# Modulated transformer layer: pooled-key attention and top-4 routed feed-forward part

A Trainium2 kernel in raw Bass, and a series of changes to it. Each change is traced through the code, then its result is given.

The kernel keeps all 32 token tiles of 128 rows in the SBUF buffer `x`. A prologue loads tables and weights, splits weight pieces into high and low F32R parts, computes the first-norm statistics `st` and `rs1`, and makes pooled keys. Each compute engine then runs `body(0, True, False)`, a loop over the entries 1 to 15 and `body(B, False, True)`, so that attention of entry b runs beside the routed feed-forward part of entry b - 1. TensorE writes its products to the banks of `ps`, ScalarE and VectorE evacuate them, GpSimd does sums and normalisation, and the sync queue moves gates, rows and results. Counting semaphores in `S` order the accesses between the engines, and many of those on one engine that depend on each other.

## The inputs

The reference program's inputs, by name, type and shape:

~~~text
L0_attn_x: float32 [16, 256, 256]
L0_attn_Wq_sem: float32 [256, 512]
L0_attn_Wk_sem: float32 [256, 128]
L0_attn_Wq_geo: float32 [256, 512]
L0_attn_Wk_geo: float32 [256, 128]
L0_attn_Wv: float32 [256, 256]
L0_attn_Wo: float32 [1024, 256]
L0_attn_logit_scale: float32 [16]
L0_ffn_w_router: float32 [256, 128]
L0_ffn_w_gate: float32 [256, 1024]
L0_ffn_w_up: float32 [256, 1024]
L0_ffn_w_down: float32 [128, 256]
L0_ffn_amplitudes: float32 [128, 8, 2]
L0_ffn_expert_scale: float32 [128]
L0_ffn_shared_w_gate: float32 [256, 256]
L0_ffn_shared_w_up: float32 [256, 256]
L0_ffn_shared_w_down: float32 [256, 256]
L0_c: float32 [16, 256]
L0_wmod: float32 [256, 1536]
~~~

## The kernel

This version passes the check below. Parts that the changes do not touch are left out, as marked.

~~~python
from contextlib import ExitStack
import concourse.bass as bass
from concourse import mybir
ALU = mybir.AluOpType
ACT = mybir.ActivationFunctionType
F32 = mybir.dt.float32
F32R = mybir.dt.float32r
BF16 = mybir.dt.bfloat16
X = mybir.AxisListType.X
P = 128
B, T, D = 16, 256, 256
NT = B * T // P
H, HKV, DH = 16, 4, 64
NP = 2
NK = P + NP
QC, KC, VC = H * DH, HKV * DH, HKV * DH
QKV = QC + KC + VC
NE, NB = 128, 8
NCH = 5
LN_EPS, EPS = 1e-5, 1e-8
HIDE = -float(2 ** 30)
TAKEN = -3.0e38
C_ID = 0
# ... lines 24 to 27 left out
C_COSL = C_SIN0 + 32
C_SINL = C_COSL + 32
C_POOL0 = C_SINL + 32
C_POOL1 = C_POOL0 + 4
C_SEL = C_POOL1 + 4
NTAB = C_SEL + P
A0, A1, A2, A3, AO, FM, FR = 0, 1, 2, 3, 4, 5, 6
def build(nc, x_in, wq_sem, wk_sem, wq_geo, wk_geo, wv, wo, logit_scale, w_router, w_gate, w_up,
          w_down, amplitudes, expert_scale, sw_gate, sw_up, sw_down, c_in, wmod, table, mask_in, out):
    gates_dram = nc.dram_tensor("gates", [B, 2, D], F32, kind="Internal").ap()
    rows_dram = nc.dram_tensor("rows", [3, B, D], F32, kind="Internal").ap()
    vw_dram = nc.dram_tensor("vw", [B, NP, H, D], F32, kind="Internal").ap()
    with ExitStack() as ctx:
        def sb(name, shape, dt=F32):
            return ctx.enter_context(nc.sbuf_tensor(name, shape, dt))
        def sem(name):
            return ctx.enter_context(nc.semaphore(name))
        ps = ctx.enter_context(nc.psum_tensor("ps", [P, 8, 512], F32))
        tab = sb("tab", [P, NTAB])
        ident = tab[:, C_ID:C_ID + P]
        pool0, pool1 = tab[:, C_POOL0:C_POOL0 + 4], tab[:, C_POOL1:C_POOL1 + 4]
        x = sb("x", [P, NT, D])
        st = sb("st", [P, NT, 2])
        rs1 = sb("rs1", [P, NT])
        modT = sb("modT", [P, B, 8])
        wqkv_h = sb("wqkv_h", [P, 2, QKV], F32R)
        wqkv_l = sb("wqkv_l", [P, 2, QKV], F32R)
# ... lines 55 to 65 left out
        mask16 = sb("mask16", [P, 3, NK], BF16)
        mhalf = sb("mhalf", [P, NT])
        early = sb("early", [P, 2560])
        probs = early[:, 0:H * NK].rearrange("p (h k) -> p h k", k=NK)
# ... lines 70 to 76 left out
        mod_a = sb("mod_a", [P, 4])
        mod_f = sb("mod_f", [P, 4])
        xh = sb("xh", [P, D])
        hf = sb("hf", [P, 2, P])
# ... lines 81 to 99 left out
        th = [stage[0][:, 256 * i:256 * i + 256] for i in range(2)]
        act_g = [stage[0][:, 512 + 256 * i:768 + 256 * i] for i in range(2)]
        acc = stage[1][:, 0:256]
        mixed = [stage[1][:, 256 + 128 * i:384 + 128 * i] for i in range(2)]
        xh2 = stage[1][:, 512:768]
        hf2 = stage[1][:, 768:1024].rearrange("p (h n) -> p h n", h=2)
        prod = sb("prod", [P, 4, 256])
        shared = [sb(f"shared{u}", [P, 256]) for u in range(2)]
        bst = sb("bst", [P, 6])
        beat = sb("beat", [P, 2])
        leps = sb("leps", [P, 1])
        mv = sb("mv", [P, 2])
        veps = sb("veps", [P, 1])
        rs2 = sb("rs2", [P, 1])
        fh = [sb(f"fh{u}", [P, 2, P], F32R) for u in range(2)]
        fl = [sb(f"fl{u}", [P, 2, P], F32R) for u in range(2)]
        lg = sb("lg", [P, NE])
        top8 = sb("top8", [P, 8])
        take = sb("take", [P, 8])
        nm = sb("nm", [P, 1])
        rest = sb("rest", [P, NE])
        ex = sb("ex", [P, NE])
# ... lines 122 to 125 left out
        coef = sb("coef", [P, NE])
        coefT = sb("coefT", [P, P])
        w8 = [sb(f"w8_{u}", [P, NB]) for u in range(2)]
        mT_h = sb("mT_h", [P, 3, P], F32R)
        mT_l = sb("mT_l", [P, 3, P], F32R)
        updf = sb("updf", [P, D])
        c_row = early[0:B, 0:768].rearrange("p (a d) -> p a d", a=3)
        modrow = early[0:B, 768:768 + 6 * D]
        cT = sb("cT", [P, 2, B])
        bst4 = sb("bst4", [P, 4, 6])
        mv4 = sb("mv4", [P, 4, 2])
        lsc = sb("lsc", [P, 2, H])
        amp = sb("amp", [P, NB, 2])
        ampp = sb("ampp", [P, NB])
        amps = sb("amps", [P, 4])
        mask_f = upd[:].rearrange("p a d -> p (a d)")[:, 0:3 * NK]
        mod_p = [sb(f"mod_p{i}", [P, 4]) for i in range(2)]
        xh0 = [early[:, 1024 * i:1024 * i + 256] for i in range(2)]
        xh1 = [early[:, 1024 * i + 256:1024 * i + 512] for i in range(2)]
        kr0 = [early[:, 1024 * i + 512:1024 * i + 768] for i in range(2)]
# ... lines 146 to 157 left out
        vrow = stage[1][0:B, 0:768].rearrange("p (r n) -> p r n", r=3)
        s127 = stage[1][0:B, 768:768 + NP * H].rearrange("p (k h) -> p k h", k=NP)
        sm127 = stage[1][0:B, 832:832 + 6 * H].rearrange("p (k h) -> p k h", k=6)
        rT = prod[:].rearrange("p a n -> p (a n)")[:, 0:8 * 48].rearrange("p (j r b) -> p j r b", j=8, r=3)
        vws = early[0:NP * B, 0:2048].rearrange("p (h n) -> p h n", n=D)
        rows_sb = updf[0:48, :]
        names = """tab_ld mask_ld c_ld mod_ld small_ld stage_ld0 stage_ld1 x_ld0 x_ld1 x_ld2 x_ld3
        silu_t silu_a silu_row cT_ps cT_copied mod_ps modrow_done gate_fix modT_ps modT_done gates_st
        lsc_exp lsc_done amp_d mix_done mask_done const_done q_scaled piece_hi piece_lo
        bn1 aggr1 stats_done rs_var rs_done
        a_xh a_ps a_hf a_hi a_lo a_kps a_ksem a_km a_krot a_kp_ps a_kp a_hp
        hp_hi hp_lo z_v_ps z_v_copied z_q_ps z_kp_ps z_chain z_exp z_row_ps z_rT z_rT_hi
        z_rT_lo z_vT_ps z_vT z_vT_hi z_vT_lo z_rows_ps z_rows z_rows_st z_vw_ps z_vw z_vw_st z_zero
        gate_a_ld gate_f_ld vw_ld row_ld
        mod_a_ready xh_ready hT_ps hf_ready h_hi h_lo kv_ps q_ps v_hi q_sem v_lo k_m q_m k_rot q_rot
        kT_ps qT_ps kp_hi kT_hi kT_lo qT_hi qT_lo s_ps nmax_ready exp_done rinv_ready p_ready
        pT_ps pT_hi pT_lo o_ps oT_hi_r oT_lo_r pp_ps ppT_ready row_ps y_ps upd_ready x_mid
        f_bn f_var f_veps f_rs f_xh f_mod f_hT_ps f_hf f_hi f_lo l_ps lg_ready top_ready nm_ready take_ready
        rest_ready ex_ready coef_ready den_ready rcp_ready rn_ready cT2_ps cT2_ready w_ps w8_ready
        gu_ps th_ready ag_ready chunk_done mix_sum mixed_ready m_ps mT_hi_r mT_lo_r d_ps updf_ready x_done
        out_st""".split()
        S = {n: sem(n) for n in names}
        block = ctx.enter_context(nc.Block())
        def d_rows(ap):
            return ap.rearrange("(h p) n -> p h n", p=P)
        def halves(stg):
            return stg[:].rearrange("p (h n) -> p h n", h=2)
        wo_rows = wo.rearrange("(t s j e) n -> s t e j n", t=2, s=2, j=JH_)
        PIECES = ["m0", "m1", "m2", "kv", "qs", "qg", "o0", "o1", "rd", "g0", "u0", "g1", "u1", "sh"]
        SPLIT = PIECES[3:]
        LOADS = {"kv": 3, "o0": 2, "o1": 2, "rd": 3, "sh": 2}
        def loads_to(i):
            return 16 * sum(LOADS.get(p, 1) for p in PIECES[i % 2:i + 1:2])
# ... lines 191 to 226 left out
        def _(sp):
# ... lines 228 to 288 left out
            def load_entry(b):
                sp.dma_start(gate_a[:], gates_dram[b, 0:1, :].to_broadcast([P, D])).then_inc(S["gate_a_ld"], 16)
                sp.dma_start(vwb[:], vw_dram[b].rearrange("k h n -> (k h) n")).then_inc(S["vw_ld"], 16)
                sp.dma_start(rowb[:], rows_dram[:, b, :]).then_inc(S["row_ld"], 16)
            def load_gate_f(f):
                sp.dma_start(gate_f[:], gates_dram[f, 1:2, :].to_broadcast([P, D])).then_inc(S["gate_f_ld"], 16)
            def store(f):
                for u in range(2):
                    sp.wait_ge(S["x_done"], 2 * f + u + 2)
                    sp.dma_start(out[f, P * u:P * u + P, :], x[:, 2 * f + u, :]).then_inc(S["out_st"], 16)
            load_entry(0)
            load_gate_f(0)
            with sp.Fori(1, B) as b:
                sp.wait_ge(S["x_mid"], b)
                load_entry(b)
                store(b - 1)
                load_gate_f(b)
            store(B - 1)
            sp.wait_ge(S["out_st"], 16 * NT)
        @block.gpsimd
        def _(gp):
            gp.memset(leps[:], LN_EPS)
            gp.memset(mhalf[:], -0.5).then_inc(S["const_done"], 1)
            for i, name in enumerate(SPLIT):
                gp.wait_ge(S["piece_hi"], i + 1)
                views = split_views(name, stage[(i + 3) % 2])
                for k, (src, hi, lo) in enumerate(views):
                    ins = gp.tensor_tensor(lo, src, hi.bitcast(F32), ALU.subtract)
                    if k == len(views) - 1:
                        ins.then_inc(S["piece_lo"], 1)
                if name == "kv":
                    gp.wait_ge(S["stats_done"], NT // 4)
                    gp.wait_ge(S["const_done"], 1)
                    gp.tensor_scalar(rs1[:], st[:, :, 1], LN_EPS, None, ALU.add).then_inc(S["rs_var"], 1)
                    gp.wait_ge(S["rs_var"], 1)
                    gp.tensor_tensor(rs1[:], rs1[:], mhalf[:], ALU.pow).then_inc(S["rs_done"], 1)
            def keys_and_queries(b):
                gp.wait_ge(S["k_m"], b + 1)
                gp.tensor_tensor(qk[:, H:, 32:64], rot1[:, H:], rot2[:, H:], ALU.add).then_inc(S["k_rot"], 1)
                gp.wait_ge(S["q_m"], b + 1)
                gp.tensor_tensor(qk[:, 0:H, 32:64], rot1[:, 0:H], rot2[:, 0:H], ALU.add).then_inc(S["q_rot"], 1)
            def normalise(b, t):
                gp.wait_ge(S["rinv_ready"], 2 * b + t + 1)
                scale = rinv[:, t, :].unsqueeze(2)
                gp.tensor_tensor(pp[:, :, 8 * t:8 * t + 8].rearrange("p k h -> p h k"),
                                 probs[:, 8 * t:8 * t + 8, P:NK], scale.to_broadcast([P, 8, NP]), ALU.mult)
                gp.tensor_tensor(probs[:, 8 * t:8 * t + 8, 0:P], probs[:, 8 * t:8 * t + 8, 0:P],
                                 scale.to_broadcast([P, 8, P]), ALU.mult).then_inc(S["p_ready"], 1)
            def ln2(n):
                gp.wait_ge(S["f_var"], n + 1)
                gp.tensor_tensor(veps[:], mv[:, 1:2], leps[:], ALU.add).then_inc(S["f_veps"], 1)
                gp.wait_ge(S["f_veps"], n + 1)
                gp.tensor_tensor(rs2[:], veps[:], mhalf[:, 0:1], ALU.pow).then_inc(S["f_rs"], 1)
            def mix_sum(n, k):
                gp.wait_ge(S["chunk_done"], NCH * n + k + 1 + 2)
                if k == 1:
                    return
                if k == 2:
                    gp.tensor_tensor(acc, prod[:, 0, :], prod[:, 1, :], ALU.add).then_inc(S["mix_sum"], 1)
                else:
                    gp.wait_ge(S["mix_sum"], 3 * n + k - 2)
                    gp.tensor_tensor(acc, acc, prod[:, k - 1, :], ALU.add).then_inc(S["mix_sum"], 1)
                if k == 4:
                    gp.wait_ge(S["mix_sum"], 3 * n + 3)
                    gp.tensor_tensor(mixed_of(n), acc[:, 0:128], acc[:, 128:256], ALU.add
                                     ).then_inc(S["mixed_ready"], 1)
            cur = [0]
            def mixed_of(n):
                return mixed[cur[0]]
            def chunk_sums(n, u, k):
                cur[0] = u
                mix_sum(n, k)
            def body(b, attn, ffn):
                f = b - 1
                if ffn:
                    ln2(2 * f + 1)
                if attn:
                    keys_and_queries(b)
                if attn:
                    normalise(b, 0)
                if ffn:
                    for k in range(1, 5):
                        chunk_sums(2 * f, 0, k)
                if attn:
                    normalise(b, 1)
                if attn:
                    ln2(2 * b)
                if ffn:
                    for k in range(1, 5):
                        chunk_sums(2 * f + 1, 1, k)
            body(0, True, False)
            with gp.Fori(1, B) as b:
                body(b, True, True)
            body(B, False, True)
        @block.tensor
        def _(pe):
            def mm3(out_, lh, ll, rh, rl, start, stop, **kw):
                pe.matmul(out_, lh, rh, start=start, stop=False, **kw)
                pe.matmul(out_, lh, rl, start=False, stop=False, **kw)
                return pe.matmul(out_, ll, rh, start=False, stop=stop, **kw)
# ... lines 389 to 406 left out
            pe.wait_ge(S["piece_lo"], 1)
            with pe.Fori(0, B // 2) as i:
                for p in range(2):
                    pe.wait_ge(S["a_xh"], 2 * i + p + 1)
# ... lines 411 to 478 left out
            def to_features(b):
                pe.wait_ge(S["xh_ready"], b + 1)
                for h in range(2):
                    ins = pe.transpose(ps[:, A3, P * h:P * h + P], xh[:, P * h:P * h + P], ident)
                ins.then_inc(S["hT_ps"], 1)
            def project(b):
                pe.wait_ge(S["h_lo"], b + 1)
                for bank, lo, n in ((A2, QC, KC + VC), (A0, 0, 512), (A1, 512, 512)):
                    for h in range(2):
                        ins = mm3(ps[:, bank, 0:n], hh[:, h, :], hl[:, h, :], wqkv_h[:, h, lo:lo + n],
                                  wqkv_l[:, h, lo:lo + n], h == 0, h == 1)
                    if bank == A2:
                        ins.then_inc(S["kv_ps"], 1)
                ins.then_inc(S["q_ps"], 1)
            def keys_T(b):
                pe.wait_ge(S["v_lo"], b + 1)
                pe.wait_ge(S["k_rot"], b + 1)
                for t in range(2):
                    ins = pe.transpose(ps[:, A2, P * t:P * t + P], qk[:, H + 2 * t:H + 2 * t + 2, :], ident)
                ins.then_inc(S["kT_ps"], 1)
            def queries_T(b):
                pe.wait_ge(S["q_rot"], b + 1)
                for t in range(2):
                    for j in range(4):
                        p = 8 * t + 2 * j
                        ins = pe.transpose(ps[:, A0 + t, P * j:P * j + P], qk[:, p:p + 2, :], ident)
                    ins.then_inc(S["qT_ps"], 1)
# ... lines 506 to 532 left out
            def values(b, t):
                if t:
                    pe.wait_ge(S["oT_lo_r"], 2 * b + 1)
                for s in range(2):
                    pe.wait_ge(S["pT_lo"], 4 * b + 2 * t + s + 1)
                    ins = mm3(ps[:, AO, :], v_h[:, t, s, :], v_l[:, t, s, :], pT_h[:, s, :], pT_l[:, s, :],
                              s == 0, s == 1)
                ins.then_inc(S["o_ps"], 1)
            def pooled_T(b):
                pe.wait_ge(S["p_ready"], 2 * b + 2)
                pe.transpose(ps[0:NP * H, A2, 0:P], pp[:].rearrange("p k h -> p (k h)"), ident
                             ).then_inc(S["pp_ps"], 1)
            def first_tile(b):
                pe.wait_ge(S["row_ld"], 16 * b + 16)
                pe.wait_ge(S["pT_lo"], 4 * b + 4)
                pe.matmul(ps[:, A3, 0:D], tab[0:3, C_SEL:C_SEL + P], rowb[:], start=True, stop=True
                          ).then_inc(S["row_ps"], 1)
# ... lines 550 to 567 left out
            def f_logits(n, u):
                pe.wait_ge(S["f_lo"], n + 1)
                for h in range(2):
                    ins = mm3(ps[:, FM, 256:384], fh[u][:, h, :], fl[u][:, h, :], wr_h[:, h, :], wr_l[:, h, :],
                              h == 0, h == 1)
                ins.then_inc(S["l_ps"], 1)
            def f_coefT(n):
                pe.wait_ge(S["coef_ready"], n + 1)
                pe.transpose(ps[:, FM, 384:512], coef[:], ident).then_inc(S["cT2_ps"], 1)
            def f_weights(n):
                pe.wait_ge(S["cT2_ready"], n + 1)
                pe.matmul(ps[:, FM, 0:NB], coefT[:], mix[:], start=True, stop=True).then_inc(S["w_ps"], 1)
            def f_chunk(n, u, k):
                bank = FR + (k + u) % 2
# ... lines 582 to 588 left out
            def f_inner_T(n, u):
                pe.wait_ge(S["mixed_ready"], n + 1)
                if isinstance(n, int) and n == NT - 1:
                    pe.wait_ge(S["x_done"], NT)
                else:
                    pe.wait_ge(S["w8_ready"], n + 2)
# ... lines 595 to 598 left out
            def f_down(n):
                pe.wait_ge(S["mT_lo_r"], n + 1)
                for k in range(3):
                    ins = mm3(ps[:, FM, 0:D], mT_h[:, k, :], mT_l[:, k, :], wd_h[:, k, :], wd_l[:, k, :],
                              k == 0, k == 2)
                ins.then_inc(S["d_ps"], 1)
# ... lines 605 to 675 left out
        def _(act):
# ... lines 677 to 680 left out
            for n in range(3):
                act.wait_ge(S["mod_ps"], n + 1)
                act.copy(modrow[:, 512 * n:512 * n + 512], ps[0:B, n, :]).then_inc(S["mod_ld"], 1)
            def split(i):
                name = SPLIT[i]
# ... lines 686 to 690 left out
                for k, (src, hi, lo) in enumerate(views):
                    ins = act.copy(hi, src)
                    if k == len(views) - 1:
                        ins.then_inc(S["piece_hi"], 1)
            for i in range(5):
                split(i)
            def first_half_keys(i):
# ... lines 698 to 703 left out
                for p in range(2):
                    act.wait_ge(S["a_kps"], 2 * i + p + 1)
                    act.copy(kr0[p].rearrange("p (g e) -> p g e", e=DH)[:, :, 0:32],
                             ps[:, 2 + p, 0:KC].rearrange("p (g e) -> p g e", e=DH)[:, :, 0:32]
                             ).then_inc(S["a_ksem"], 1)
            with act.Fori(0, B // 2) as i:
                first_half_keys(i)
            for i in range(5, len(SPLIT)):
# ... lines 712 to 714 left out
            def hidden(b):
                act.wait_ge(S["hT_ps"], b + 1)
                for h in range(2):
                    ins = act.activation(hf[:, h, :], ps[:, A3, P * h:P * h + P], ACT.Identity,
                                         bias=mod_a[:, 2 + h:3 + h], scale=mod_a[:, h:h + 1])
                ins.then_inc(S["hf_ready"], 1)
            def semantic(b):
                act.wait_ge(S["kv_ps"], b + 1)
                act.copy(qk[:, H:, 0:32], ps[:, A2, 0:KC].rearrange("p (g e) -> p g e", e=DH)[:, :, 0:32])
                v4 = ps[:, A2, KC:KC + VC].rearrange("p (t s e) -> p t s e", t=2, s=2)
                act.copy(v_h[:, :, 0, 0:64], v4[:, :, 0, :])
                act.copy(v_h[:, :, 1, 64:128], v4[:, :, 1, :]).then_inc(S["v_hi"], 1)
                act.wait_ge(S["q_ps"], b + 1)
                act.copy(qk[:, 0:H, 0:32], ps[:, A0:A0 + 2, :].rearrange("p a (h e) -> p (a h) e", e=DH)[:, :, 0:32]
                         ).then_inc(S["q_sem"], 1)
            def split_qk(b):
                act.wait_ge(S["kT_ps"], b + 1)
                for s in range(2):
                    r = slice(64 * s, 64 * s + 64)
                    ins = act.copy(kT_h[r, :, s, 0:P], ps[r, A2, 0:256].rearrange("p (t k) -> p t k", t=2))
                ins.then_inc(S["kT_hi"], 1)
                for t in range(2):
                    act.wait_ge(S["qT_ps"], 2 * b + t + 1)
                    act.copy(qT_h[:, 4 * t:4 * t + 4, :], ps[:, A0 + t, :].rearrange("p (j k) -> p j k", j=4)
                             ).then_inc(S["qT_hi"], 1)
            def exps(b, t):
                act.wait_ge(S["nmax_ready"], 2 * b + t + 1)
                for i in range(8):
                    ins = act.activation(probs[:, 8 * t + i, :], ps[:, A0 + i // 3, NK * (i % 3):NK * (i % 3) + NK],
                                         ACT.Exp, bias=nmax[:, t, i:i + 1], accum_out=psums[:, t, i:i + 1])
                ins.then_inc(S["exp_done"], 1)
            def split_probs(b, t, s):
                act.wait_ge(S["pT_ps"], 4 * b + 2 * t + s + 1)
                act.copy(pT_h[:, s, :], ps[:, A3, :]).then_inc(S["pT_hi"], 1)
            def split_out(b, t):
                act.wait_ge(S["o_ps"], 2 * b + t + 1)
                act.copy(oT_h[:, 4 * t:4 * t + 4, :], ps[:, AO, :].rearrange("p (j k) -> p j k", j=4)
                         ).then_inc(S["oT_hi_r"], 1)
            def pooled(b):
                act.wait_ge(S["pp_ps"], b + 1)
                act.copy(ppT[:], ps[0:NP * H, A2, 0:P]).then_inc(S["ppT_ready"], 1)
            def f_hidden(n):
                act.wait_ge(S["f_hT_ps"], n + 1)
                for h in range(2):
                    ins = act.activation(hf2[:, h, :], ps[:, FM, P * h:P * h + P], ACT.Identity,
                                         bias=mod_f[:, 2 + h:3 + h], scale=mod_f[:, h:h + 1])
                ins.then_inc(S["f_hf"], 1)
            def f_route(n):
                act.wait_ge(S["nm_ready"], n + 1)
                act.activation(ex[:], lg[:], ACT.Exp, bias=nm[:, 0:1], accum_out=zsum[:]).then_inc(S["ex_ready"], 1)
            def f_coefT(n):
                act.wait_ge(S["cT2_ps"], n + 1)
                act.copy(coefT[:], ps[:, FM, 384:512]).then_inc(S["cT2_ready"], 1)
            def f_tanh(n, u, k):
                act.wait_ge(S["gu_ps"], NCH * n + k + 1)
                act.activation(th[(k + u) % 2], ps[:, FR + (k + u) % 2, 0:256], ACT.Tanh, scale=0.5
                               ).then_inc(S["th_ready"], 1)
            def f_inner(n):
                act.wait_ge(S["m_ps"], n + 1)
                act.copy(mT_h[:], ps[:, FM, 0:384].rearrange("p (k n) -> p k n", k=3)).then_inc(S["mT_hi_r"], 1)
            def body(b, attn, ffn):
                f = b - 1
                n0, n1 = 2 * f, 2 * f + 1
                if attn:
                    hidden(b)
                if ffn:
                    f_tanh(n0, 0, 0)
                    f_hidden(n1)
                if attn:
                    semantic(b)
                if ffn:
                    f_tanh(n0, 0, 1)
                    f_route(n1)
                if attn:
                    split_qk(b)
                if ffn:
                    f_tanh(n0, 0, 2)
                    f_coefT(n1)
                    f_tanh(n0, 0, 3)
                if attn:
                    exps(b, 0)
                if ffn:
                    f_tanh(n0, 0, 4)
                if attn:
                    split_probs(b, 0, 0)
                if ffn:
                    f_tanh(n1, 1, 0)
                if attn:
                    exps(b, 1)
                    split_probs(b, 0, 1)
                if ffn:
                    f_inner(n0)
                    f_tanh(n1, 1, 1)
                if attn:
                    split_out(b, 0)
                    split_probs(b, 1, 0)
                    split_probs(b, 1, 1)
                    pooled(b)
                    split_out(b, 1)
                if ffn:
                    f_tanh(n1, 1, 2)
                if attn:
                    f_hidden(2 * b)
                if ffn:
                    f_tanh(n1, 1, 3)
                if attn:
                    f_route(2 * b)
                if ffn:
                    f_tanh(n1, 1, 4)
                if attn:
                    f_coefT(2 * b)
                if ffn:
                    f_inner(n1)
            body(0, True, False)
            with act.Fori(1, B) as b:
                body(b, True, True)
            body(B, False, True)
        @block.vector
        def _(ve):
            cs1, sn1 = tab[:, C_COS1:C_COS1 + 32], tab[:, C_SIN1:C_SIN1 + 32]
            cs0, sn0 = tab[:, C_COS0:C_COS0 + 32], tab[:, C_SIN0:C_SIN0 + 32]
            def carrier(s, value):
                ve.wait_ge(s, value)
                ve.tensor_copy(beat[:, 1:2], beat[:, 0:1])
            def over_heads(ap, n):
                return ap.unsqueeze(1).to_broadcast([ap.shape[0], n, ap.shape[1]])
            def rotate_products(m1, m2, src, cs, sn, n):
                ve.tensor_tensor(m1, src[:, :, 32:64], over_heads(cs, n), ALU.mult)
                ve.tensor_tensor(m2[:, :, 0:16], src[:, :, 48:64], over_heads(sn[:, 0:16], n), ALU.mult)
                return ve.tensor_tensor(m2[:, :, 16:32], src[:, :, 32:48], over_heads(sn[:, 16:32], n), ALU.mult)
            ve.wait_ge(S["silu_t"], 1)
            ve.scalar_tensor_tensor(c_row[:, 1, :], c_row[:, 1, :], 1.0, c_row[:, 0, :], ALU.add, ALU.mult
                                    ).then_inc(S["silu_a"], 1)
            ve.wait_ge(S["silu_a"], 1)
            ve.tensor_scalar(c_row[:, 2, :], c_row[:, 1, :], 0.5, None, ALU.mult).then_inc(S["silu_row"], 1)
            ve.wait_ge(S["cT_ps"], 1)
            ve.tensor_copy(cT[:], ps[:, AO, 0:32].rearrange("p (h b) -> p h b", h=2)).then_inc(S["cT_copied"], 1)
            ve.wait_ge(S["mask_ld"], 16)
            ve.tensor_copy(mask16[:], mask_f.rearrange("p (a k) -> p a k", a=3))
            ve.wait_ge(S["tab_ld"], 16)
            ve.tensor_copy(id16[:], ident).then_inc(S["mask_done"], 1)
            ve.memset(take[:], TAKEN)
            ve.memset(beat[:], 0.0)
            ve.memset(den[:], 0.0).then_inc(S["chunk_done"], 2)
            ve.memset(rn[:], 0.0).then_inc(S["x_done"], 1)
            ve.wait_ge(S["lsc_exp"], 1)
            ve.tensor_scalar(lsc[:, 0, :], lsc[:, 1, :], 32.0 ** -0.5, None, ALU.mult).then_inc(S["lsc_done"], 1)
            ve.wait_ge(S["small_ld"], 48)
            ve.tensor_tensor(amp[:], amp[:], amp[:], ALU.mult).then_inc(S["amp_d"], 1)
            ve.wait_ge(S["amp_d"], 1)
            ve.tensor_tensor(ampp[:], amp[:, :, 0], amp[:, :, 1], ALU.add).then_inc(S["amp_d"], 1)
            ve.wait_ge(S["amp_d"], 2)
            ve.tensor_reduce(amps[:, 0:1], ampp[:], X, ALU.add).then_inc(S["amp_d"], 1)
            ve.wait_ge(S["amp_d"], 3)
            ve.tensor_scalar(amps[:, 1:2], amps[:, 0:1], EPS, None, ALU.add).then_inc(S["amp_d"], 1)
            ve.wait_ge(S["amp_d"], 4)
            ve.reciprocal(amps[:, 3:4], amps[:, 1:2]).then_inc(S["amp_d"], 1)
# ... lines 872 to 877 left out
            g_sign, g_neg = upd[0:B], prod[0:B, 0:2, :]
            ve.tensor_scalar(ups, ups, 1.0, None, ALU.add).then_inc(S["modrow_done"], 4)
            ve.wait_ge(S["mask_done"], 1)
            ve.tensor_scalar(g_sign, gates, 0.0, 2.0, ALU.is_ge, ALU.mult).then_inc(S["gate_fix"], 1)
            ve.wait_ge(S["gate_fix"], 1)
            ve.tensor_scalar(g_neg, gates, -1.0, None, ALU.mult).then_inc(S["gate_fix"], 1)
            ve.wait_ge(S["gate_fix"], 2)
            ve.tensor_tensor(gates, gates, g_neg, ALU.max).then_inc(S["gate_fix"], 1)
            ve.wait_ge(S["gate_fix"], 3)
            ve.tensor_scalar(gates, gates, 0.25, None, ALU.max).then_inc(S["gate_fix"], 1)
            ve.wait_ge(S["gate_fix"], 4)
            ve.scalar_tensor_tensor(gates, g_sign, -1.0, gates, ALU.add, ALU.mult).then_inc(S["gate_fix"], 1)
            ve.wait_ge(S["modT_ps"], 1)
            ve.tensor_copy(modT[:], ps[:, AO, 32:160].rearrange("p (k b) -> p b k", k=8)).then_inc(S["modT_done"], 1)
            for q in range(2):
                ve.wait_ge(S[f"x_ld{q}"], 16)
            for q in range(2, 4):
                ve.wait_ge(S[f"x_ld{q}"], 16)
            with ve.Fori(0, NT // 4) as i:
                for u in range(4):
                    ins = ve.bn_stats(bst4[:, u, :], x[:, 4 * i + u, :])
                ins.then_inc(S["bn1"], 1)
                carrier(S["bn1"], i + 1)
                for u in range(4):
                    ins = ve.bn_aggr(mv4[:, u, :], bst4[:, u, :])
                ins.then_inc(S["aggr1"], 1)
                ve.wait_ge(S["aggr1"], i + 1)
                ve.tensor_scalar(st[:, bass.ds(4 * i, 4), :], mv4[:], 1.0, None, ALU.mult).then_inc(S["stats_done"], 1)
            ve.wait_ge(S["lsc_done"], 1)
            for n, name in enumerate(("qs", "qg")):
                i = PIECES.index(name)
                ve.wait_ge(S[f"stage_ld{i % 2}"], loads_to(i))
                for h in range(2):
                    w = halves(stage[i % 2])[:, h, :].rearrange("p (h e) -> p h e", e=32)
                    ins = ve.tensor_tensor(w, w, lsc[:, 0, :].unsqueeze(2).to_broadcast([P, H, 32]), ALU.mult)
                ins.then_inc(S["q_scaled"], 1)
            zero = early[:, 2300:2560]
# ... lines 915 to 924 left out
            ins.then_inc(S["z_zero"], 1)
            ve.wait_ge(S["rs_done"], 1)
            ve.wait_ge(S["modT_done"], 1)
            ve.wait_ge(S["gates_st"], 32)
            with ve.Fori(0, B // 2) as i:
                for p in range(2):
                    b = 2 * i + p
                    ve.tensor_copy(mod_p[p][:], modT[:, b, 0:4])
                    for u, dst in ((0, xh0[p]), (1, xh1[p])):
                        ins = ve.tensor_scalar(dst, x[:, 2 * b + u, :], st[:, 2 * b + u, 0:1], rs1[:, bass.ds(2 * b + u, 1)],
                                               ALU.subtract, ALU.mult)
                    ins.then_inc(S["a_xh"], 1)
                for p in range(2):
# ... lines 938 to 940 left out
                    for h in range(2):
                        ins = ve.tensor_scalar(hpool[:, h, :, b], ps[:, p, 256 + 4 * h:260 + 4 * h],
                                               mod_p[p][:, h:h + 1], mod_p[p][:, 2 + h:3 + h], ALU.mult, ALU.add)
                    ins.then_inc(S["a_hp"], 1)
                    ve.wait_ge(S["a_hi"], b + 1)
# ... lines 946 to 952 left out
                for p in range(2):
                    b = 2 * i + p
                    ve.wait_ge(S["a_km"], b + 1)
                    ve.tensor_tensor(kr0[p].rearrange("p (g e) -> p g e", e=DH)[:, :, 32:64], rk1[p], rk2[p],
                                     ALU.add).then_inc(S["a_krot"], 1)
                for p in range(2):
                    b = 2 * i + p
                    ve.wait_ge(S["a_kp_ps"], b + 1)
                    ve.tensor_scalar(kpool[:, b], ps[:, 4 + p, 0:4].rearrange("p (t k) -> p t k", t=2), 1.0, None,
                                     ALU.mult).then_inc(S["a_kp"], 1)
            ve.wait_ge(S["a_hp"], B)
# ... lines 964 to 973 left out
            def link(ins):
                z[0] += 1
                ins.then_inc(S["z_chain"], 1)
                ve.wait_ge(S["z_chain"], z[0])
# ... lines 978 to 1045 left out
            def normed(b):
                ve.tensor_scalar(mod_a[:], modT[:, b, 0:4], 1.0, None, ALU.mult)
                ve.tensor_scalar(xh[:], x[:, 2 * b + 1, :], st[:, 2 * b + 1, 0:1], rs1[:, bass.ds(2 * b + 1, 1)],
                                 ALU.subtract, ALU.mult).then_inc(S["xh_ready"], 1)
                for s in range(2):
                    r = slice(64 * s, 64 * s + 64)
                    ins = ve.tensor_scalar(kT_h[r, :, s, P:NK], kpool[r, b], 1.0, None, ALU.mult)
                ins.then_inc(S["kp_hi"], 1)
                ve.wait_ge(S["kp_hi"], 2 * b + 1)
# ... lines 1055 to 1059 left out
            def split_h(b):
                ve.wait_ge(S["hf_ready"], b + 1)
                ve.tensor_copy(hh[:], hf[:]).then_inc(S["h_hi"], 1)
                ve.wait_ge(S["h_hi"], b + 1)
                ve.tensor_tensor(hl[:], hf[:], hh[:].bitcast(F32), ALU.subtract).then_inc(S["h_lo"], 1)
            def rotate_k(b):
                ve.wait_ge(S["v_hi"], b + 1)
                rotate_products(rot1[:, H:], rot2[:, H:], ps[:, A2, 0:KC].rearrange("p (g e) -> p g e", e=DH),
                                cs1, sn1, HKV).then_inc(S["k_m"], 1)
                v4 = ps[:, A2, KC:KC + VC].rearrange("p (t s e) -> p t s e", t=2, s=2)
                ve.tensor_tensor(v_l[:, :, 0, 0:64], v4[:, :, 0, :], v_h[:, :, 0, 0:64].bitcast(F32), ALU.subtract)
                ve.tensor_tensor(v_l[:, :, 1, 64:128], v4[:, :, 1, :], v_h[:, :, 1, 64:128].bitcast(F32),
                                 ALU.subtract).then_inc(S["v_lo"], 1)
            def rotate_q(b):
                ve.wait_ge(S["q_sem"], b + 1)
                rotate_products(rot1[:, 0:H], rot2[:, 0:H],
                                ps[:, A0:A0 + 2, :].rearrange("p a (h e) -> p (a h) e", e=DH),
                                cs1, sn1, H).then_inc(S["q_m"], 1)
# ... lines 1078 to 1089 left out
            def maxima(b, t):
                ve.wait_ge(S["s_ps"], 2 * b + t + 1)
                s6 = ps[:, A0:A0 + 2, 0:3 * NK].rearrange("p a (h k) -> p a h k", k=NK)
                ve.tensor_reduce(nmax[:, t, 0:6], s6, X, ALU.max, negate=True)
                s2 = ps[:, A2, 0:2 * NK].rearrange("p (h k) -> p h k", k=NK)
                ve.tensor_reduce(nmax[:, t, 6:8], s2, X, ALU.max, negate=True).then_inc(S["nmax_ready"], 1)
            def inverse_sums(b, t):
                ve.wait_ge(S["exp_done"], 2 * b + t + 1)
                ve.reciprocal(rinv[:, t, :], psums[:, t, :]).then_inc(S["rinv_ready"], 1)
            def split_probs(b, t, s):
                ve.wait_ge(S["pT_hi"], 4 * b + 2 * t + s + 1)
                ve.tensor_tensor(pT_l[:, s, :], ps[:, A3, :], pT_h[:, s, :].bitcast(F32), ALU.subtract
                                 ).then_inc(S["pT_lo"], 1)
            def split_out(b, t):
                ve.wait_ge(S["oT_hi_r"], 2 * b + t + 1)
                ve.tensor_tensor(oT_l[:, 4 * t:4 * t + 4, :], ps[:, AO, :].rearrange("p (j k) -> p j k", j=4),
                                 oT_h[:, 4 * t:4 * t + 4, :].bitcast(F32), ALU.subtract
                                 ).then_inc(S["oT_lo_r"], 1)
            def add_attention(b):
# ... lines 1109 to 1111 left out
                ve.wait_ge(S["upd_ready"], 2 * b + 1)
                ve.tensor_tensor(x[:, 2 * b, :], x[:, 2 * b, :], upd[:, 0, :], ALU.add)
                ve.wait_ge(S["y_ps"], b + 1)
                ve.tensor_tensor(upd[:, 1, :], ps[:, AO, 0:D], gate_a[:], ALU.mult).then_inc(S["upd_ready"], 1)
                ve.wait_ge(S["upd_ready"], 2 * b + 2)
                ve.tensor_tensor(x[:, 2 * b + 1, :], x[:, 2 * b + 1, :], upd[:, 1, :], ALU.add
                                 ).then_inc(S["x_mid"], 1)
            def f_norm(n, f, u):
                if u == 0:
                    ve.wait_ge(S["x_mid"], f + 1)
                    ve.tensor_scalar(mod_f[:], modT[:, f, 4:8], 1.0, None, ALU.mult)
                ve.bn_stats(bst[:], x[:, n, :]).then_inc(S["f_bn"], 1)
                carrier(S["f_bn"], n + 1)
                ve.bn_aggr(mv[:], bst[:]).then_inc(S["f_var"], 1)
                ve.wait_ge(S["f_rs"], n + 1)
                ve.wait_ge(S["f_var"], n + 1)
                ve.tensor_scalar(xh2, x[:, n, :], mv[:, 0:1], rs2[:, 0:1], ALU.subtract, ALU.mult
                                 ).then_inc(S["f_xh"], 1)
            def f_split(n, u):
                ve.wait_ge(S["f_hf"], n + 1)
                ve.tensor_copy(fh[u][:], hf2).then_inc(S["f_hi"], 1)
                ve.wait_ge(S["f_hi"], n + 1)
                ve.tensor_tensor(fl[u][:], hf2, fh[u][:].bitcast(F32), ALU.subtract).then_inc(S["f_lo"], 1)
            def f_top4(n):
                ve.wait_ge(S["l_ps"], n + 1)
                ve.tensor_copy(lg[:], ps[:, FM, 256:384]).then_inc(S["lg_ready"], 1)
                ve.max(top8[:], ps[:, FM, 256:384]).then_inc(S["top_ready"], 1)
                ve.wait_ge(S["top_ready"], n + 1)
                ve.tensor_copy(take[:, 0:4], top8[:, 0:4]).then_inc(S["take_ready"], 1)
                ve.wait_ge(S["take_ready"], n + 1)
                ve.tensor_scalar(nm[:], top8[:, 0:1], -1.0, None, ALU.mult).then_inc(S["nm_ready"], 1)
                ve.match_replace(rest[:], take[:], lg[:], TAKEN).then_inc(S["rest_ready"], 1)
                ve.wait_ge(S["rest_ready"], n + 1)
                ve.wait_ge(S["ex_ready"], n + 1)
                ve.scalar_tensor_tensor(coef[:], rest[:], 0.999 * TAKEN, ex[:], ALU.is_le, ALU.mult,
                                        accum_out=s4[:]).then_inc(S["coef_ready"], 1)
                ve.wait_ge(S["coef_ready"], n + 1)
                ve.scalar_tensor_tensor(den[:, 0:1], zsum[:], EPS, s4[:], ALU.mult, ALU.add
                                        ).then_inc(S["den_ready"], 1)
                ve.wait_ge(S["den_ready"], n + 1)
                ve.reciprocal(den[:, 1:2], den[:, 0:1]).then_inc(S["rcp_ready"], 1)
                ve.wait_ge(S["rcp_ready"], n + 1)
            def f_weights(n, u):
                ve.wait_ge(S["w_ps"], n + 1)
                ve.tensor_scalar(w8[u][:], ps[:, FM, 0:NB], den[:, 1:2], 0.5, ALU.mult, ALU.mult
                                 ).then_inc(S["w8_ready"], 1)
            def f_chunk(n, u, k):
                r = (k + u) % 2
                ve.wait_ge(S["th_ready"], NCH * n + k + 1)
                bank = ps[:, FR + r, :]
                ve.scalar_tensor_tensor(act_g[r], th[r], 1.0, bank[:, 0:256], ALU.add, ALU.mult
                                        ).then_inc(S["ag_ready"], 1)
                ve.wait_ge(S["ag_ready"], NCH * n + k + 1)
# ... lines 1165 to 1175 left out
            def f_inner(n):
                ve.wait_ge(S["mT_hi_r"], n + 1)
                ve.tensor_tensor(mT_l[:], ps[:, FM, 0:384].rearrange("p (k n) -> p k n", k=3),
                                 mT_h[:].bitcast(F32), ALU.subtract).then_inc(S["mT_lo_r"], 1)
            def f_add(n, f, u):
                ve.wait_ge(S["d_ps"], n + 1)
                if u == 0:
                    ve.wait_ge(S["gate_f_ld"], 16 * f + 16)
                ve.tensor_tensor(updf[:], ps[:, FM, 0:D], gate_f[:], ALU.mult).then_inc(S["updf_ready"], 1)
                ve.wait_ge(S["updf_ready"], n + 1)
                ve.tensor_tensor(x[:, n, :], x[:, n, :], updf[:], ALU.add).then_inc(S["x_done"], 1)
            def body(b, attn, ffn):
                f = b - 1
# ... lines 1189 to 1256 left out
JH_ = H // HKV
Z_MAX = 8
Z_ROW_C = 17
_INS = ['L0_attn_x', 'L0_attn_Wq_sem', 'L0_attn_Wk_sem', 'L0_attn_Wq_geo', 'L0_attn_Wk_geo', 'L0_attn_Wv',
# ... lines 1261 to 1268 left out
    def rotary(pos, c, s):
        ang = (pos.astype(np.float32)[:, None] * freq).astype(np.float32)
        tab[:, c:c + 32] = np.concatenate([np.cos(ang), np.cos(ang)], 1)
        tab[:, s:s + 32] = np.concatenate([-np.sin(ang), np.sin(ang)], 1)
# ... lines 1273 to 1286 left out
def kernel(**inputs):
# ... lines 1288 to 1294 left out
    for name, a in named:
        arrays[f"in_{name}_dram"] = a
        args.append(nc.dram_tensor(f"in_{name}_dram", a.shape, mybir.dt.from_np(a.dtype), kind="ExternalInput").ap())
    args.append(nc.dram_tensor("out_0_dram", (B, T, D), F32, kind="ExternalOutput").ap())
# ... lines 1299 to 1302 left out
~~~

## The check

Each version is built for the chip and then run in the instruction-level simulator with its race detector on. The run must end, and the outputs must be finite and agree with the reference within bounds. A version can fail by a data race (a PSUM bank conflict among them), a semaphore race, a deadlock, NaN or inf, wrong values, a read of memory that it has not written, or a refusal by the build. The simulator fills memory that was never written with NaN and refuses most reads of bytes that still belong to an earlier tile.

## Change 1, to the kernel above

~~~diff
--- before.py
+++ after.py
@@ -106,8 +106,6 @@
         prod = sb("prod", [P, 4, 256])
         shared = [sb(f"shared{u}", [P, 256]) for u in range(2)]
         bst = sb("bst", [P, 6])
-        beat = sb("beat", [P, 2])
-        leps = sb("leps", [P, 1])
         mv = sb("mv", [P, 2])
         veps = sb("veps", [P, 1])
         rs2 = sb("rs2", [P, 1])
@@ -132,8 +130,7 @@
         c_row = early[0:B, 0:768].rearrange("p (a d) -> p a d", a=3)
         modrow = early[0:B, 768:768 + 6 * D]
         cT = sb("cT", [P, 2, B])
-        bst4 = sb("bst4", [P, 4, 6])
-        mv4 = sb("mv4", [P, 4, 2])
+        bst1 = [sb(f"bst1_{i}", [P, 6]) for i in range(2)]
         lsc = sb("lsc", [P, 2, H])
         amp = sb("amp", [P, NB, 2])
         ampp = sb("ampp", [P, NB])
@@ -164,7 +161,7 @@
         names = """tab_ld mask_ld c_ld mod_ld small_ld stage_ld0 stage_ld1 x_ld0 x_ld1 x_ld2 x_ld3
         silu_t silu_a silu_row cT_ps cT_copied mod_ps modrow_done gate_fix modT_ps modT_done gates_st
         lsc_exp lsc_done amp_d mix_done mask_done const_done q_scaled piece_hi piece_lo
-        bn1 aggr1 stats_done rs_var rs_done
+        bn1 stats_done rs_var rs_done
         a_xh a_ps a_hf a_hi a_lo a_kps a_ksem a_km a_krot a_kp_ps a_kp a_hp
         hp_hi hp_lo z_v_ps z_v_copied z_q_ps z_kp_ps z_chain z_exp z_row_ps z_rT z_rT_hi
         z_rT_lo z_vT_ps z_vT z_vT_hi z_vT_lo z_rows_ps z_rows z_rows_st z_vw_ps z_vw z_vw_st z_zero
@@ -307,7 +304,6 @@
             sp.wait_ge(S["out_st"], 16 * NT)
         @block.gpsimd
         def _(gp):
-            gp.memset(leps[:], LN_EPS)
             gp.memset(mhalf[:], -0.5).then_inc(S["const_done"], 1)
             for i, name in enumerate(SPLIT):
                 gp.wait_ge(S["piece_hi"], i + 1)
@@ -336,7 +332,7 @@
                                  scale.to_broadcast([P, 8, P]), ALU.mult).then_inc(S["p_ready"], 1)
             def ln2(n):
                 gp.wait_ge(S["f_var"], n + 1)
-                gp.tensor_tensor(veps[:], mv[:, 1:2], leps[:], ALU.add).then_inc(S["f_veps"], 1)
+                gp.tensor_scalar(veps[:], mv[:, 1:2], LN_EPS, None, ALU.add).then_inc(S["f_veps"], 1)
                 gp.wait_ge(S["f_veps"], n + 1)
                 gp.tensor_tensor(rs2[:], veps[:], mhalf[:, 0:1], ALU.pow).then_inc(S["f_rs"], 1)
             def mix_sum(n, k):
@@ -760,6 +756,8 @@
                                          bias=mod_f[:, 2 + h:3 + h], scale=mod_f[:, h:h + 1])
                 ins.then_inc(S["f_hf"], 1)
             def f_route(n):
+                act.wait_ge(S["l_ps"], n + 1)
+                act.copy(lg[:], ps[:, FM, 256:384]).then_inc(S["lg_ready"], 1)
                 act.wait_ge(S["nm_ready"], n + 1)
                 act.activation(ex[:], lg[:], ACT.Exp, bias=nm[:, 0:1], accum_out=zsum[:]).then_inc(S["ex_ready"], 1)
             def f_coefT(n):
@@ -833,9 +831,6 @@
         def _(ve):
             cs1, sn1 = tab[:, C_COS1:C_COS1 + 32], tab[:, C_SIN1:C_SIN1 + 32]
             cs0, sn0 = tab[:, C_COS0:C_COS0 + 32], tab[:, C_SIN0:C_SIN0 + 32]
-            def carrier(s, value):
-                ve.wait_ge(s, value)
-                ve.tensor_copy(beat[:, 1:2], beat[:, 0:1])
             def over_heads(ap, n):
                 return ap.unsqueeze(1).to_broadcast([ap.shape[0], n, ap.shape[1]])
             def rotate_products(m1, m2, src, cs, sn, n):
@@ -853,8 +848,7 @@
             ve.tensor_copy(mask16[:], mask_f.rearrange("p (a k) -> p a k", a=3))
             ve.wait_ge(S["tab_ld"], 16)
             ve.tensor_copy(id16[:], ident).then_inc(S["mask_done"], 1)
-            ve.memset(take[:], TAKEN)
-            ve.memset(beat[:], 0.0)
+            ve.memset(take[:], TAKEN).then_inc(S["stats_done"], 2)
             ve.memset(den[:], 0.0).then_inc(S["chunk_done"], 2)
             ve.memset(rn[:], 0.0).then_inc(S["x_done"], 1)
             ve.wait_ge(S["lsc_exp"], 1)
@@ -893,16 +887,13 @@
                 ve.wait_ge(S[f"x_ld{q}"], 16)
             for q in range(2, 4):
                 ve.wait_ge(S[f"x_ld{q}"], 16)
-            with ve.Fori(0, NT // 4) as i:
-                for u in range(4):
-                    ins = ve.bn_stats(bst4[:, u, :], x[:, 4 * i + u, :])
-                ins.then_inc(S["bn1"], 1)
-                carrier(S["bn1"], i + 1)
-                for u in range(4):
-                    ins = ve.bn_aggr(mv4[:, u, :], bst4[:, u, :])
-                ins.then_inc(S["aggr1"], 1)
-                ve.wait_ge(S["aggr1"], i + 1)
-                ve.tensor_scalar(st[:, bass.ds(4 * i, 4), :], mv4[:], 1.0, None, ALU.mult).then_inc(S["stats_done"], 1)
+            with ve.Fori(0, NT // 2) as i:
+                for u in range(2):
+                    ve.wait_ge(S["stats_done"], 2 * i + u + 1)
+                    ve.bn_stats(bst1[u][:], x[:, 2 * i + u, :]).then_inc(S["bn1"], 1)
+                for u in range(2):
+                    ve.wait_ge(S["bn1"], 2 * i + u + 1)
+                    ve.bn_aggr(st[:, 2 * i + u, :], bst1[u][:]).then_inc(S["stats_done"], 1)
             ve.wait_ge(S["lsc_done"], 1)
             for n, name in enumerate(("qs", "qg")):
                 i = PIECES.index(name)
@@ -1118,10 +1109,10 @@
                                  ).then_inc(S["x_mid"], 1)
             def f_norm(n, f, u):
                 if u == 0:
+                    ve.tensor_scalar(mod_f[:], modT[:, f, 4:8], 1.0, None, ALU.mult)
                     ve.wait_ge(S["x_mid"], f + 1)
-                    ve.tensor_scalar(mod_f[:], modT[:, f, 4:8], 1.0, None, ALU.mult)
                 ve.bn_stats(bst[:], x[:, n, :]).then_inc(S["f_bn"], 1)
-                carrier(S["f_bn"], n + 1)
+                ve.wait_ge(S["f_bn"], n + 1)
                 ve.bn_aggr(mv[:], bst[:]).then_inc(S["f_var"], 1)
                 ve.wait_ge(S["f_rs"], n + 1)
                 ve.wait_ge(S["f_var"], n + 1)
@@ -1133,13 +1124,12 @@
                 ve.wait_ge(S["f_hi"], n + 1)
                 ve.tensor_tensor(fl[u][:], hf2, fh[u][:].bitcast(F32), ALU.subtract).then_inc(S["f_lo"], 1)
             def f_top4(n):
-                ve.wait_ge(S["l_ps"], n + 1)
-                ve.tensor_copy(lg[:], ps[:, FM, 256:384]).then_inc(S["lg_ready"], 1)
-                ve.max(top8[:], ps[:, FM, 256:384]).then_inc(S["top_ready"], 1)
+                ve.wait_ge(S["lg_ready"], n + 1)
+                ve.max(top8[:], lg[:]).then_inc(S["top_ready"], 1)
                 ve.wait_ge(S["top_ready"], n + 1)
+                ve.tensor_scalar(nm[:], top8[:, 0:1], -1.0, None, ALU.mult).then_inc(S["nm_ready"], 1)
                 ve.tensor_copy(take[:, 0:4], top8[:, 0:4]).then_inc(S["take_ready"], 1)
                 ve.wait_ge(S["take_ready"], n + 1)
-                ve.tensor_scalar(nm[:], top8[:, 0:1], -1.0, None, ALU.mult).then_inc(S["nm_ready"], 1)
                 ve.match_replace(rest[:], take[:], lg[:], TAKEN).then_inc(S["rest_ready"], 1)
                 ve.wait_ge(S["rest_ready"], n + 1)
                 ve.wait_ge(S["ex_ready"], n + 1)
~~~

The change computes first-norm statistics tile by tile through `bst1`, removes `carrier`, `beat` and `leps`, and lets ScalarE copy the router logits into `lg`. Two things are to be checked: whether `f_route` overwrites `lg` only after the previous tile's `match_replace` has read it, and whether GpSimd's wait for `NT // 4` on `stats_done` covers every write of `st` that `rs1` is computed from.

On ScalarE, `f_route` for tile n writes `lg` behind `act.wait_ge(S["l_ps"], n + 1)`. Ahead of it in ScalarE's `body` stands `f_coefT` for tile n - 1, which waits until `cT2_ps` is n. TensorE raises that count only after `coef_ready` has reached n, and VectorE issues the `coef` instruction behind its waits on `rest_ready` and `ex_ready`. The `match_replace` and the exponential of tile n - 1 have therefore read `lg`, and this place holds.

`stats_done` gets 2 from `ve.memset(take[:], TAKEN)` and then 1 from each `bn_aggr` into `st`. The loop has NT // 2 = 16 trips of two tiles, so the full count is 34. GpSimd keeps `gp.wait_ge(S["stats_done"], NT // 4)`, a threshold of 8, which six `bn_aggr` reach.

The `tensor_scalar` behind that wait reads `st[:, :, 1]`, the variances of all 32 tiles. The wait on `const_done` counts only GpSimd's own memset, so no printed wait covers tiles 6 to 31. GpSimd reads columns of `st` that VectorE has not written.

Verdict: it reads memory that it has not written, or goes out of bounds.

Result: the version read memory that it had not written, or went out of bounds.

~~~text
RuntimeError: Attempt to read data for sbuf tensor st (id: 8) accessed memory that's partially uninitialized
~~~

## Change 2, to the kernel above

This one passes the check and is taken as given; later changes start from it.

~~~diff
--- before.py
+++ after.py
@@ -336,7 +336,7 @@
                                  scale.to_broadcast([P, 8, P]), ALU.mult).then_inc(S["p_ready"], 1)
             def ln2(n):
                 gp.wait_ge(S["f_var"], n + 1)
-                gp.tensor_tensor(veps[:], mv[:, 1:2], leps[:], ALU.add).then_inc(S["f_veps"], 1)
+                gp.tensor_scalar(veps[:], mv[:, 1:2], LN_EPS, None, ALU.add).then_inc(S["f_veps"], 1)
                 gp.wait_ge(S["f_veps"], n + 1)
                 gp.tensor_tensor(rs2[:], veps[:], mhalf[:, 0:1], ALU.pow).then_inc(S["f_rs"], 1)
             def mix_sum(n, k):
~~~

## Change 3, on top of change 2

~~~diff
--- before.py
+++ after.py
@@ -132,8 +132,7 @@
         c_row = early[0:B, 0:768].rearrange("p (a d) -> p a d", a=3)
         modrow = early[0:B, 768:768 + 6 * D]
         cT = sb("cT", [P, 2, B])
-        bst4 = sb("bst4", [P, 4, 6])
-        mv4 = sb("mv4", [P, 4, 2])
+        bst1 = [sb(f"bst1_{i}", [P, 6]) for i in range(2)]
         lsc = sb("lsc", [P, 2, H])
         amp = sb("amp", [P, NB, 2])
         ampp = sb("ampp", [P, NB])
@@ -164,7 +163,7 @@
         names = """tab_ld mask_ld c_ld mod_ld small_ld stage_ld0 stage_ld1 x_ld0 x_ld1 x_ld2 x_ld3
         silu_t silu_a silu_row cT_ps cT_copied mod_ps modrow_done gate_fix modT_ps modT_done gates_st
         lsc_exp lsc_done amp_d mix_done mask_done const_done q_scaled piece_hi piece_lo
-        bn1 aggr1 stats_done rs_var rs_done
+        bn1 stats_done rs_var rs_done
         a_xh a_ps a_hf a_hi a_lo a_kps a_ksem a_km a_krot a_kp_ps a_kp a_hp
         hp_hi hp_lo z_v_ps z_v_copied z_q_ps z_kp_ps z_chain z_exp z_row_ps z_rT z_rT_hi
         z_rT_lo z_vT_ps z_vT z_vT_hi z_vT_lo z_rows_ps z_rows z_rows_st z_vw_ps z_vw z_vw_st z_zero
@@ -307,7 +306,6 @@
             sp.wait_ge(S["out_st"], 16 * NT)
         @block.gpsimd
         def _(gp):
-            gp.memset(leps[:], LN_EPS)
             gp.memset(mhalf[:], -0.5).then_inc(S["const_done"], 1)
             for i, name in enumerate(SPLIT):
                 gp.wait_ge(S["piece_hi"], i + 1)
@@ -317,7 +315,7 @@
                     if k == len(views) - 1:
                         ins.then_inc(S["piece_lo"], 1)
                 if name == "kv":
-                    gp.wait_ge(S["stats_done"], NT // 4)
+                    gp.wait_ge(S["stats_done"], NT + 2)
                     gp.wait_ge(S["const_done"], 1)
                     gp.tensor_scalar(rs1[:], st[:, :, 1], LN_EPS, None, ALU.add).then_inc(S["rs_var"], 1)
                     gp.wait_ge(S["rs_var"], 1)
@@ -760,6 +758,8 @@
                                          bias=mod_f[:, 2 + h:3 + h], scale=mod_f[:, h:h + 1])
                 ins.then_inc(S["f_hf"], 1)
             def f_route(n):
+                act.wait_ge(S["l_ps"], n + 1)
+                act.copy(lg[:], ps[:, FM, 256:384]).then_inc(S["lg_ready"], 1)
                 act.wait_ge(S["nm_ready"], n + 1)
                 act.activation(ex[:], lg[:], ACT.Exp, bias=nm[:, 0:1], accum_out=zsum[:]).then_inc(S["ex_ready"], 1)
             def f_coefT(n):
@@ -833,9 +833,6 @@
         def _(ve):
             cs1, sn1 = tab[:, C_COS1:C_COS1 + 32], tab[:, C_SIN1:C_SIN1 + 32]
             cs0, sn0 = tab[:, C_COS0:C_COS0 + 32], tab[:, C_SIN0:C_SIN0 + 32]
-            def carrier(s, value):
-                ve.wait_ge(s, value)
-                ve.tensor_copy(beat[:, 1:2], beat[:, 0:1])
             def over_heads(ap, n):
                 return ap.unsqueeze(1).to_broadcast([ap.shape[0], n, ap.shape[1]])
             def rotate_products(m1, m2, src, cs, sn, n):
@@ -853,8 +850,7 @@
             ve.tensor_copy(mask16[:], mask_f.rearrange("p (a k) -> p a k", a=3))
             ve.wait_ge(S["tab_ld"], 16)
             ve.tensor_copy(id16[:], ident).then_inc(S["mask_done"], 1)
-            ve.memset(take[:], TAKEN)
-            ve.memset(beat[:], 0.0)
+            ve.memset(take[:], TAKEN).then_inc(S["stats_done"], 2)
             ve.memset(den[:], 0.0).then_inc(S["chunk_done"], 2)
             ve.memset(rn[:], 0.0).then_inc(S["x_done"], 1)
             ve.wait_ge(S["lsc_exp"], 1)
@@ -893,16 +889,13 @@
                 ve.wait_ge(S[f"x_ld{q}"], 16)
             for q in range(2, 4):
                 ve.wait_ge(S[f"x_ld{q}"], 16)
-            with ve.Fori(0, NT // 4) as i:
-                for u in range(4):
-                    ins = ve.bn_stats(bst4[:, u, :], x[:, 4 * i + u, :])
-                ins.then_inc(S["bn1"], 1)
-                carrier(S["bn1"], i + 1)
-                for u in range(4):
-                    ins = ve.bn_aggr(mv4[:, u, :], bst4[:, u, :])
-                ins.then_inc(S["aggr1"], 1)
-                ve.wait_ge(S["aggr1"], i + 1)
-                ve.tensor_scalar(st[:, bass.ds(4 * i, 4), :], mv4[:], 1.0, None, ALU.mult).then_inc(S["stats_done"], 1)
+            with ve.Fori(0, NT // 2) as i:
+                for u in range(2):
+                    ve.wait_ge(S["stats_done"], 2 * i + u + 1)
+                    ve.bn_stats(bst1[u][:], x[:, 2 * i + u, :]).then_inc(S["bn1"], 1)
+                for u in range(2):
+                    ve.wait_ge(S["bn1"], 2 * i + u + 1)
+                    ve.bn_aggr(st[:, 2 * i + u, :], bst1[u][:]).then_inc(S["stats_done"], 1)
             ve.wait_ge(S["lsc_done"], 1)
             for n, name in enumerate(("qs", "qg")):
                 i = PIECES.index(name)
@@ -1118,10 +1111,10 @@
                                  ).then_inc(S["x_mid"], 1)
             def f_norm(n, f, u):
                 if u == 0:
+                    ve.tensor_scalar(mod_f[:], modT[:, f, 4:8], 1.0, None, ALU.mult)
                     ve.wait_ge(S["x_mid"], f + 1)
-                    ve.tensor_scalar(mod_f[:], modT[:, f, 4:8], 1.0, None, ALU.mult)
                 ve.bn_stats(bst[:], x[:, n, :]).then_inc(S["f_bn"], 1)
-                carrier(S["f_bn"], n + 1)
+                ve.wait_ge(S["f_bn"], n + 1)
                 ve.bn_aggr(mv[:], bst[:]).then_inc(S["f_var"], 1)
                 ve.wait_ge(S["f_rs"], n + 1)
                 ve.wait_ge(S["f_var"], n + 1)
@@ -1133,13 +1126,12 @@
                 ve.wait_ge(S["f_hi"], n + 1)
                 ve.tensor_tensor(fl[u][:], hf2, fh[u][:].bitcast(F32), ALU.subtract).then_inc(S["f_lo"], 1)
             def f_top4(n):
-                ve.wait_ge(S["l_ps"], n + 1)
-                ve.tensor_copy(lg[:], ps[:, FM, 256:384]).then_inc(S["lg_ready"], 1)
-                ve.max(top8[:], ps[:, FM, 256:384]).then_inc(S["top_ready"], 1)
+                ve.wait_ge(S["lg_ready"], n + 1)
+                ve.max(top8[:], lg[:]).then_inc(S["top_ready"], 1)
                 ve.wait_ge(S["top_ready"], n + 1)
+                ve.tensor_scalar(nm[:], top8[:, 0:1], -1.0, None, ALU.mult).then_inc(S["nm_ready"], 1)
                 ve.tensor_copy(take[:, 0:4], top8[:, 0:4]).then_inc(S["take_ready"], 1)
                 ve.wait_ge(S["take_ready"], n + 1)
-                ve.tensor_scalar(nm[:], top8[:, 0:1], -1.0, None, ALU.mult).then_inc(S["nm_ready"], 1)
                 ve.match_replace(rest[:], take[:], lg[:], TAKEN).then_inc(S["rest_ready"], 1)
                 ve.wait_ge(S["rest_ready"], n + 1)
                 ve.wait_ge(S["ex_ready"], n + 1)
~~~

The change computes first-norm statistics tile by tile through `bst1`, with a new `stats_done` count, drops the `carrier` copies, and moves the copy into `lg` to ScalarE. Two things are to be checked: whether each `stats_done` threshold, with the initial increment of 2, covers the accesses to `bst1` and `st` it guards, and whether `f_route` writes `lg` only after its previous readers finish.

`ve.memset(take[:], TAKEN)` adds 2 to `stats_done`, and each `bn_aggr` adds 1. The `bn_stats` of tile 2i + u waits for 2i + u + 1. That is the 2 plus 2i + u - 1 aggregations, the last being that of tile 2(i - 1) + u, the previous reader of `bst1[u]`. On the first trip the waits for 1 and 2 are met by the memset. Each `bn_aggr` waits until `bn1` counts its own `bn_stats`; the Trainium skill, in "PSUM — Partial Sum Buffer", calls VectorE's queue strict FIFO. GpSimd waits for NT + 2 = 34, which is 2 plus 16 trips of two, so all of `st` is written before `rs1`.

ScalarE writes `lg` in `f_route`. In its `body`, `f_coefT` of the previous tile comes first and waits on `cT2_ps`. TensorE raises that after `coef_ready`, and VectorE's `coef` instruction waits on `rest_ready` and `ex_ready`. The earlier `wait_ge` on `top_ready` covers `ve.max`. All three readers of the previous `lg` have finished, and the new readers wait on `lg_ready` or `nm_ready`. VectorE waits for `lg_ready` where it used to read the logits in bank `FM`, so every count it raises afterwards, `coef_ready` among them, still follows that read. `nm` is rewritten after the wait on `ex_ready` of the tile before. The write of `mod_f` now stands ahead of the wait on `x_mid`; VectorE raises that count itself, so the move passes no wait for another engine.

Verdict: it passes the check.

Result: the version passed the check.

## Change 4, on top of change 2

~~~diff
--- before.py
+++ after.py
@@ -317,7 +317,7 @@
                     if k == len(views) - 1:
                         ins.then_inc(S["piece_lo"], 1)
                 if name == "kv":
-                    gp.wait_ge(S["stats_done"], NT // 4)
+                    gp.wait_ge(S["stats_done"], NT + 2)
                     gp.wait_ge(S["const_done"], 1)
                     gp.tensor_scalar(rs1[:], st[:, :, 1], LN_EPS, None, ALU.add).then_inc(S["rs_var"], 1)
                     gp.wait_ge(S["rs_var"], 1)
@@ -360,10 +360,10 @@
                 mix_sum(n, k)
             def body(b, attn, ffn):
                 f = b - 1
+                if attn:
+                    keys_and_queries(b)
                 if ffn:
                     ln2(2 * f + 1)
-                if attn:
-                    keys_and_queries(b)
                 if attn:
                     normalise(b, 0)
                 if ffn:
~~~

The change raises GpSimd's `stats_done` threshold to `NT + 2` and puts `keys_and_queries` ahead of the first `ln2` in GpSimd's `body`. Two things are to be checked: whether VectorE's increments of `stats_done` reach `NT + 2`, and whether VectorE can signal `k_m` and `q_m` for an entry without first waiting for the `f_rs` of that `ln2`.

In the version it starts from, VectorE's statistics loop is `with ve.Fori(0, NT // 4) as i:`, and one `tensor_scalar` per trip raises `stats_done` by 1. NT is 32, so eight trips bring the count to 8. No other printed instruction adds to it. GpSimd now waits for NT + 2 = 34 after the `kv` piece. The `pow` that raises `rs_done` stands behind that wait, and VectorE goes on to `ve.wait_ge(S["rs_done"], 1)`. GpSimd needs 26 more counts that VectorE has no instruction to give, and VectorE needs a count that GpSimd never reaches.

The new order in `body` holds a second fault. At b = 1 GpSimd would wait for `k_m` at 2 before `ln2(1)`. `rotate_k(1)` needs `v_hi` from `semantic(1)`, which ScalarE places after `f_hidden(1)`. That function takes the normalised features of tile 1, which VectorE writes to `xh2` behind the wait for `f_rs` at 2. `ln2(1)` would supply it. The wait on `stats_done` precedes `body`, so the kernel stops there first.

Verdict: it deadlocks.

Result: the version deadlocked.

~~~text
DeadlockException: Deadlock detected!
simulate(): machine quiescent with 27 timeline(s) still parked — deadlock:
  The program has branches, so an instruction said to be still to come may never run.
  Core 0: PL is stuck at I-189 (EventSemaphore, just before kernel.py:322): stats_done (Sem133) is 8 and must be >= 34. Everything found on this core that adds to it has run; DVE I-1638 (TensorScalarPtr, kernel.py:905) is the last in program order.
  Core 0: DVE is stuck at I-1660 (EventSemaphore, just after kernel.py:924): rs_done (Sem135) is 0 and must be >= 1. PL I-192 (Ten
~~~
